# Second sweep: splitting the reused weights into float32r words over the first two batches, with the matching start-up order of loads and left-hand sums

A Trainium2 kernel in Tile, reviewed for correctness before it was run.

## The reference

~~~python
import numpy as np
import jax
import jax.numpy as jnp
def _softmax(x, axis=-1):
    return jax.nn.softmax(x, axis=axis)
def _gelu(x):
    return jax.nn.gelu(x, approximate=True)
def _silu(x):
    return jax.nn.silu(x)
def _sigmoid(x):
    return jax.nn.sigmoid(x)
def _layernorm(x, axis=-1, eps=1e-5):
    m = jnp.mean(x, axis=axis, keepdims=True)
    v = jnp.var(x, axis=axis, keepdims=True)
    return (x - m) / jnp.sqrt(v + eps)
def _scatter_add(tgt, idx, src, axis=0):
    return tgt.at[idx].add(src)
def _segment_sum(src, seg, n):
    return jax.ops.segment_sum(src, seg, n)
kernel_name = 'mk_adj_preln_d1_adj_768_5037e4'
def setup_inputs(seed: int = 0):
    np.random.seed(seed)
    _w = jnp.asarray
    def _rec_inputs():
        import jax
        import jax.numpy as jnp
        _gk = jax.random.key(seed)
        x = -0.001003 + 1 * jax.random.normal(jax.random.fold_in(_gk, 1), (64, 256, 768), jnp.float32)
        _a = jax.random.bernoulli(jax.random.fold_in(_gk, 2), 0.015625, (64, 256, 256))
        adj = _a.astype(jnp.int32)
        return x, adj
    x, adj = _rec_inputs()
    def _L0_gnn_setup():
        import jax, jax.numpy as jnp
        import numpy as np
        B, L, H = (8, 256, 768)
        R = 128
        NUM_REL = 80
        NUM_BASE = NUM_REL // 2
        key = jax.random.key(seed)
        ks = jax.random.split(key, 12)
        s = 0.02
        E = jax.random.normal(ks[3], (NUM_REL, R), jnp.float32) * s
        E = E.at[0].set(0.0)
        return {'hidden_states': jax.random.normal(ks[0], (B, L, H), jnp.float32), 'heads': jax.random.randint(ks[1], (B, L, L), 0, 2), 'rels': jax.random.randint(ks[2], (B, L, L), 0, NUM_BASE), 'E': E, 'Wadj': jax.random.normal(ks[4], (H, H), jnp.float32) * s, 'badj': jnp.zeros((H,), jnp.float32), 'Wrev': jax.random.normal(ks[5], (H, H), jnp.float32) * s, 'brev': jnp.zeros((H,), jnp.float32), 'Wself': jax.random.normal(ks[6], (H, H), jnp.float32) * s, 'bself': jnp.zeros((H,), jnp.float32), 'Wr': jax.random.normal(ks[7], (H, R), jnp.float32) * s, 'br': jnp.zeros((H,), jnp.float32), 'Wrr': jax.random.normal(ks[8], (H, R), jnp.float32) * s, 'brr': jnp.zeros((H,), jnp.float32)}
    _L0_gnn_all = _L0_gnn_setup()
    _L0_gnn_in = {k: v for k, v in _L0_gnn_all.items() if k in ('E', 'Wadj', 'badj', 'Wrev', 'brev', 'Wself', 'bself', 'Wr', 'br', 'Wrr', 'brr', )}
    del _L0_gnn_all
    return {
        "x": x,
        "adj": adj,
        "L0_gnn_E": _L0_gnn_in["E"],
        "L0_gnn_Wadj": _L0_gnn_in["Wadj"],
        "L0_gnn_badj": _L0_gnn_in["badj"],
        "L0_gnn_Wrev": _L0_gnn_in["Wrev"],
        "L0_gnn_brev": _L0_gnn_in["brev"],
        "L0_gnn_Wself": _L0_gnn_in["Wself"],
        "L0_gnn_bself": _L0_gnn_in["bself"],
        "L0_gnn_Wr": _L0_gnn_in["Wr"],
        "L0_gnn_br": _L0_gnn_in["br"],
        "L0_gnn_Wrr": _L0_gnn_in["Wrr"],
        "L0_gnn_brr": _L0_gnn_in["brr"],
    }
def reference(x, adj, L0_gnn_E, L0_gnn_Wadj, L0_gnn_badj, L0_gnn_Wrev, L0_gnn_brev, L0_gnn_Wself, L0_gnn_bself, L0_gnn_Wr, L0_gnn_br, L0_gnn_Wrr, L0_gnn_brr):
    import jax
    import jax.numpy as jnp
    def _L0_gnn_ref(hidden_states, heads, rels, E, Wadj, badj, Wrev, brev, Wself, bself, Wr, br, Wrr, brr):
        import jax, jax.numpy as jnp
        import numpy as np
        B, L, H = (8, 256, 768)
        R = 128
        NUM_REL = 80
        NUM_BASE = NUM_REL // 2
        hs = hidden_states
        adj = heads.astype(hs.dtype)
        radj = jnp.swapaxes(adj, 1, 2)
        deg = adj.sum(-1)
        rdeg = radj.sum(-1)
        deg_c = jnp.where(deg > 0, deg, 1.0)
        rdeg_c = jnp.where(rdeg > 0, rdeg, 1.0)
        ctx = jnp.matmul(adj, hs @ Wadj.T + badj) / deg_c[..., None]
        ctx = ctx + jnp.matmul(radj, hs @ Wrev.T + brev) / rdeg_c[..., None]
        ctx = ctx + hs @ Wself.T + bself
        agg = jnp.einsum('bij,bijr->bir', adj, E[rels])
        rel = agg @ Wr.T + br * deg[..., None]
        rr = jnp.swapaxes(rels, 1, 2) + NUM_BASE
        rr = jnp.where(rr > NUM_BASE, rr, 0)
        ragg = jnp.einsum('bij,bijr->bir', radj, E[rr])
        rel = rel + ragg @ Wrr.T + brr * rdeg[..., None]
        return ctx + rel
    h = jnp.maximum(_layernorm(x, axis=-1), 0.0)
    x = x + _L0_gnn_ref(h, adj, adj, L0_gnn_E, L0_gnn_Wadj, L0_gnn_badj, L0_gnn_Wrev, L0_gnn_brev, L0_gnn_Wself, L0_gnn_bself, L0_gnn_Wr, L0_gnn_br, L0_gnn_Wrr, L0_gnn_brr)
    return x
~~~

## The kernel before

This version passed the check below.

~~~python
from contextlib import ExitStack
import concourse.bass as bass
import concourse.tile as tile
from concourse import mybir
from concourse.bass import ts
from concourse.masks import make_identity
from concourse._compat import with_exitstack
F32 = mybir.dt.float32
F32R = mybir.dt.float32r
BF16 = mybir.dt.bfloat16
I32 = mybir.dt.int32
AF = mybir.ActivationFunctionType
ALU = mybir.AluOpType
AX = mybir.AxisListType
P = 128
EPS = 1e-5
NMEAN, RSTD, RDEG, RRDEG = 8, 9, 10, 11
FIRST = -4096
STEP = 4096.0
PRODUCTS = {
    5: ("b0+b1", "+10"),
    7: ("a1+a2", "+22"),
    9: ("a0+a2", "+20"),
    15: ("b1+b2", "+11"),
    10: ("b2-a1", "+22 -11"),
    11: ("a1", "-12 +22 +10"),
    2: ("a2+b2", "+21 -01 -22"),
    3: ("a1+b1", "+12 -02 -11"),
    8: ("a1+b0+b1", "+02 -10"),
    6: ("a0+a2+b2", "+01 -20"),
    4: ("b2", "+21 -11 -20"),
    14: ("a0+a1+b0+b1", "-02"),
    12: ("a0+a2+b0+b2", "-01"),
    13: ("a0", "-00 +20 +02"),
    1: ("b0", "-00 +10 +01"),
}
LEFT1 = {
    "b0+b1": ("b0", ALU.add, "b1", "t0"),
    "b2-a1": ("b2", ALU.subtract, "a1", "t1"),
    "a1+b1": ("a1", ALU.add, "b1", "t2"),
    "a1+b0+b1": ("a1+b1", ALU.add, "b0", "b0"),
    "a0+a1+b0+b1": ("a0", ALU.add, "a1+b0+b1", "b1"),
    "a2+b2": ("a2", ALU.add, "b2", "a2"),
}
LEFT2 = {
    "a0+a2": ("a0", ALU.add, "a2", "a0"),
    "a1+a2": ("a1", ALU.add, "a2", "a1"),
    "a0+a2+b2": ("a0+a2", ALU.add, "b2", "a2"),
    "b1+b2": ("b1", ALU.add, "b2", "b1"),
    "a0+a2+b0+b2": ("b0", ALU.add, "a0+a2+b2", "a0+a2"),
}
ROWS = ((0, 1, None), (1, 2, None), (0, None, 2), (0, 2, 0), (1, None, 1), (1, 1, 0))
ORDER1 = (
    (5, "y", None, ((1, 1, 0),)),
    (10, "z", None, ((1, 1, 2),)),
    (8, "y", None, ((1, 1, 2),)),
    (11, "w", None, ((-1, 0, 2),)),
    (14, "y", 2, ((-1, 0, 2),)),
    (3, "w", 1, ((1, 1, 2),)),
    (13, "y", 3, ((-1, 0, 0),)),
    (2, "z", 0, ((1, 0, 1),)),
)
ORDER2 = (
    (7, "v", None, None),
    (9, "x", None, ((1, 0, 0),)),
    (15, "u", None, None),
    (7, "v", None, ((1, 0, 1, 2),)),
    (6, "x", None, ((1, 0, 1),)),
    (15, "u", None, ((1, 1, 1, 2),)),
    (4, "t", None, None),
    (12, "x", 4, ((-1, 1, 1),)),
    (4, "t", None, ((-1, 0, 1), (1, 1, 1))),
    (9, "x", None, None),
    (1, "x", 5, ((-1, 1, 0),)),
)
WORDS = {9: (5, 10), 7: (8, 11), 15: (14, 3), 4: (13, 2)}
LEFT_WORDS = (("x", "t0"), ("a", "a", "t1"), ("adj", "row", "t2"))
@with_exitstack
def kernel_body(
    ctx: ExitStack,
    tc: tile.TileContext,
    x: bass.AP,
    x_t: bass.AP,
    adj: bass.AP,
    e_t: bass.AP,
    wadj_t: bass.AP,
    wrev_t: bass.AP,
    wself_t: bass.AP,
    wr_t: bass.AP,
    wrr_t: bass.AP,
    bias: bass.AP,
    out: bass.AP,
):
    nc = tc.nc
    B, L, H = x.shape
    NREL = e_t.shape[1]
    NBASE = NREL // 2
    C = L // P
    F = H // P
    HO = H // 2
    NB = H // 3
    NROW = 5
    x_v = x.rearrange("b (c p) d -> b p c d", p=P)
    xt_v = x_t.rearrange("b (f p) i -> b p f i", p=P)
    adj_v = adj.rearrange("b (c p) s j -> b p c s j", p=P)
    out_v = out.rearrange("b (c p) d -> b p c d", p=P)
    const = ctx.enter_context(tc.tile_pool(name="const", bufs=1))
    ident = const.tile([P, P], F32, name="ident")
    make_identity(nc, ident)
    ones = const.tile([P, 1], F32, name="ones")
    nc.vector.memset(ones, 1.0)
    half = const.tile([P, C], F32, name="half")
    nc.vector.memset(half, -0.5)
    others = const.tile([P, B], F32, name="others")
    flag = const.tile([1, 1], I32, name="flag")
    def main_path(main: ExitStack):
        pool1 = main.enter_context(tc.tile_pool(name="pool1", bufs=1))
        pool2 = main.enter_context(tc.tile_pool(name="pool2", bufs=2))
        pool3 = main.enter_context(tc.tile_pool(name="pool3", bufs=3))
        dram = main.enter_context(tc.tile_pool(name="dram", bufs=3, space=bass.MemoryType.DRAM))
        kept = main.enter_context(tc.tile_pool(name="kept", bufs=1, space=bass.MemoryType.DRAM))
        ps3 = main.enter_context(tc.tile_pool(name="ps3", bufs=3, space=bass.MemoryType.PSUM))
        ps2 = main.enter_context(tc.tile_pool(name="ps2", bufs=2, space=bass.MemoryType.PSUM))
        ps1 = main.enter_context(tc.tile_pool(name="ps1", bufs=1, space=bass.MemoryType.PSUM))
        W = {n: pool1.tile([P, F, NB], F32, name=f"w{n}") for n in PRODUCTS}
        rows = pool1.tile([P, len(ROWS), NB], F32R, name="rows")
        hilo = pool1.tile([P, 2, C, H], F32R, tag="hilo", name="hilo")
        xT = pool1.tile([P, F, L], F32, tag="xT", name="xT")
        tok = [pool1.tile([P, C, NROW], F32, name=f"tok{i}") for i in range(2)]
        cols = [pool1.tile([P, C, 64], F32, name=f"cols{i}") for i in range(2)]
        def load_weights(products):
            for n in products:
                right = PRODUCTS[n][1]
                k, o = int(right[1]), int(right[2])
                v = (wadj_t, wrev_t, wself_t)[k].rearrange("(f p) o -> p f o", p=P)
                nc.sync.dma_start(W[n], v[:, :, ts(o, NB)])
        single = {right[1:]: n for n, (_, right) in PRODUCTS.items() if len(right) == 3}
        turned = set()
        def turn(n):
            if PRODUCTS[n][1][0] == "-" and n not in turned:
                nc.scalar.activation(W[n], W[n], AF.Copy, scale=-1.0)
                turned.add(n)
        def combine_weights(n, eng):
            first, *others = PRODUCTS[n][1].split()
            if not others:
                turn(n)
            for k, other in enumerate(others):
                m = single[other[1:]]
                turn(m)
                if other[0] == PRODUCTS[m][1][0]:
                    if first[0] == "-" and k == 0:
                        eng.tensor_tensor(W[n], W[m], W[n], op=ALU.subtract)
                    else:
                        eng.tensor_tensor(W[n], W[n], W[m], op=ALU.add)
                else:
                    assert first[0] == "+" or k > 0
                    eng.tensor_tensor(W[n], W[n], W[m], op=ALU.subtract)
        R = {}
        def load_rows():
            sizes = {"full": len(ROWS) * NB, "brow": H, "pick": 2 * P, "eT": NREL}
            work = pool2.tile([P, sum(sizes.values())], F32, tag="X", name="rows_work")
            wr = pool2.tile([P, 2, H], F32, tag="Xs", name="rows_wr")
            at = 0
            for n, size in sizes.items():
                R[n] = work[:, at : at + size]
                at += size
            for k in range(2):
                R[f"wr{k}"] = wr[:, k, :]
            nc.gpsimd.memset(work[:, : at - NREL], 0.0)
            R["full"] = R["full"].rearrange("p (k n) -> p k n", n=NB)
            R["pick"] = R["pick"].rearrange("p (k n) -> p k n", n=P)
            brow = R["brow"]
            nc.sync.dma_start(R["eT"], e_t)
            nc.sync.dma_start(R["wr0"], wr_t)
            nc.sync.dma_start(R["wr1"], wrr_t)
            for q in range(4):
                nc.sync.dma_start(brow[q * 32 : q * 32 + NROW, :], bias)
        def prepare_rows():
            eT, brow, pick = (R[n] for n in ("eT", "brow", "pick"))
            wr = R["wr0"], R["wr1"]
            for k, at in ((0, 1), (1, NBASE + 1)):
                to = pick[:, k, :].rearrange("p (q r) -> p q r", q=4)[:, :, 3 + k]
                nc.scalar.activation(to, eT[:, at : at + 1].to_broadcast([P, 4]), AF.Copy)
            for n in range(2):
                pr = ps2.tile([P, 512], F32, tag="pa", name=f"pr{n}")
                for k in range(2):
                    nc.tensor.matmul(pr[:, :HO], pick[:, k, :], wr[k][:, ts(n, HO)], start=(k == 0), stop=(k == 1))
                nc.vector.tensor_add(brow[:, ts(n, HO)], brow[:, ts(n, HO)], pr[:, :HO])
        def place_rows():
            brow, full = R["brow"], R["full"]
            hi = W[1].bitcast(F32R)
            for c in range(C):
                at = slice(c * 64, (c + 1) * 64)
                for k, (of, plus, minus) in enumerate(ROWS):
                    if of == c and minus is None:
                        nc.scalar.activation(full[at, k, :], brow[at, ts(plus, NB)], AF.Copy)
                    elif of == c and plus is None:
                        nc.scalar.activation(full[at, k, :], brow[at, ts(minus, NB)], AF.Copy, scale=-1.0)
                    elif of == c:
                        nc.gpsimd.tensor_tensor(
                            full[at, k, :], brow[at, ts(plus, NB)], brow[at, ts(minus, NB)], op=ALU.subtract
                        )
            nc.scalar.activation(hi, full, AF.Copy)
            nc.gpsimd.tensor_tensor(rows, full, hi.bitcast(F32), op=ALU.subtract)
            for q in (0, 2):
                at = slice(q * 32, (q + 1) * 32)
                nc.scalar.activation(rows[at], hi[at].bitcast(F32), AF.Copy)
        S = [{} for _ in range(B)]
        def load_x(b):
            s = S[b]
            s["x"] = pool1.tile([P, C, H], F32, tag="x", name=f"x_{b}")
            nc.sync.dma_start(s["x"], x_v[b])
        def load_adj(b):
            s = S[b]
            s["adj"] = pool1.tile([P, C, 2, L], I32, tag="adj", name=f"adj_{b}")
            nc.sync.dma_start(s["adj"], adj_v[b])
        def load_xt(b):
            s = S[b]
            nc.sync.dma_start(xT, xt_v[b])
        def load_sums(b, sweep):
            s = S[b]
            s["o"] = pool2.tile([P, C, H], F32, tag="o", name=f"o{sweep}_{b}")
            nc.sync.dma_start(s["o"], x_v[b] if sweep == 1 else s["sums"])
        def store_sums(b, c, sweep):
            s = S[b]
            if sweep == 1 and "sums" not in s:
                s["sums"] = kept.tile([P, C, H], F32, name=f"sums_{b}")
            to = s["sums"] if sweep == 1 else out_v[b]
            nc.sync.dma_start(to[:, c, :], s["o"][:, c, :])
        def degrees(b):
            s = S[b]
            t = tok[b % 2]
            s["a"] = pool2.tile([P, C, 2, L], F32R, tag="a", name=f"a_{b}")
            s["squares"] = pool2.tile([P, C], F32, tag="squares", name=f"squares_{b}")
            for c in range(C):
                for k in range(2):
                    nc.scalar.activation(s["a"][:, c, k, :], s["adj"][:, c, k, :], AF.Copy, accum_out=t[:, c, 4 - k : 5 - k])
                junk = pool1.tile([P, L], BF16, tag="junk", name=f"junk_{b}_{c}")
                nc.scalar.activation(junk, s["adj"][:, c, 1, :], AF.Square, accum_out=s["squares"][:, c : c + 1])
        def statistics(b):
            s = S[b]
            t, v = tok[b % 2], cols[b % 2]
            stats = pool2.tile([P, C, 2, 6], F32, tag="stats", name=f"stats_{b}")
            for c in range(C):
                for n in range(2):
                    nc.vector.bn_stats(stats[:, c, n, :], s["x"][:, c, ts(n, HO)])
                nc.vector.bn_aggr(v[:, c, NMEAN : RSTD + 1], stats[:, c, :, :])
            nc.vector.tensor_scalar(v[:, :, RSTD], v[:, :, RSTD], EPS, None, op0=ALU.add)
            nc.gpsimd.tensor_tensor(v[:, :, RSTD], v[:, :, RSTD], half, op=ALU.pow)
            nc.vector.tensor_scalar(v[:, :, NMEAN], v[:, :, NMEAN], -1.0, None, op0=ALU.mult)
            rest = pool2.tile([P, C], F32, tag="rest", name=f"rest_{b}")
            nc.vector.scalar_tensor_tensor(
                rest, s["squares"], 1.0, t[:, :, 3], op0=ALU.mult, op1=ALU.subtract, accum_out=others[:, b : b + 1]
            )
            nc.vector.tensor_scalar(t[:, :, 0:2], t[:, :, 3:5], 0.0, None, op0=ALU.is_gt)
            nc.vector.tensor_scalar(v[:, :, RDEG : RRDEG + 1], t[:, :, 3:5], 1.0, None, op0=ALU.max)
            nc.vector.reciprocal(v[:, :, RDEG : RRDEG + 1], v[:, :, RDEG : RRDEG + 1])
            to = v.rearrange("p c (k r) -> p c k r", k=2)[:, :, :, :NROW]
            nc.vector.tensor_copy(to, t.unsqueeze(2).to_broadcast([P, C, 2, NROW]))
        def spread(b):
            s = S[b]
            v = cols[b % 2]
            pt = ps1.tile([P, P], F32, tag="pt", name=f"pt_{b}")
            nc.tensor.transpose(pt, v.rearrange("p c k -> p (c k)"), ident)
            line = pool2.tile([P, P], F32, tag="line", name=f"line_{b}")
            nc.scalar.activation(line, pt, AF.Copy)
            s["tokT"] = pool3.tile([P, P], F32R, tag="tokT", name=f"tokT_{b}")
            nc.scalar.activation(s["tokT"], line, AF.Copy)
            d = dram.tile([4, C, P], F32, tag="d", name=f"d_{b}")
            for c in range(C):
                nc.sync.dma_start(d[:, c, :], line[c * 64 + NMEAN : c * 64 + RRDEG + 1, :])
            s["row"] = pool1.tile([P, 4, L], F32, tag="row", name=f"row_{b}")
            nc.sync.dma_start(
                s["row"].rearrange("p k i -> p (k i)"), d.rearrange("k c p -> (k c p)").partition_broadcast(P)
            )
            s["line"] = kept.tile([P, P], F32, name=f"kept_line_{b}")
            nc.sync.dma_start(s["line"], line)
        def normalise(b, c, last):
            s = S[b]
            v = cols[b % 2]
            rstd = v[:, c, RSTD : RSTD + 1]
            hx, hi, lo = (v[:, c, :] for v in (s["x"], hilo[:, 0], hilo[:, 1]))
            if last:
                nc.vector.scalar_tensor_tensor(lo, hx, rstd, hi.bitcast(F32), op0=ALU.mult, op1=ALU.subtract)
            else:
                nc.scalar.activation(hx, hx, AF.Relu, bias=v[:, c, NMEAN : NMEAN + 1])
                nc.scalar.activation(hi, hx, AF.Copy, scale=rstd)
        def new_left(b, sweep):
            s = S[b]
            third = sweep == 2 and b % 3 == 0 and b > 0
            s["X"] = (pool1 if third else pool2).tile(
                [P, F, 2, L], F32, tag="hilo" if third else "X", name=f"X{sweep}_{b}"
            )
            s["Xs"] = (pool1 if third else pool2).tile([P, F, L], F32, tag="xT" if third else "Xs", name=f"Xs{sweep}_{b}")
            s["L"] = {f"{'ab'[c]}{k}": s["X"][:, :, k, ts(c, P)] for c in range(C) for k in range(2)}
            s["L"] |= {f"{'ab'[c]}2": s["Xs"][:, :, ts(c, P)] for c in range(C)}
        def store_left(b):
            s = S[b]
            for n, many in (("X", 2), ("Xs", 1)):
                s["kept_" + n] = kept.tile([P, F, many, L], F32, name=f"kept_{n}_{b}")
                nc.scalar.dma_start(s["kept_" + n], s[n] if many > 1 else s[n].unsqueeze(2))
        def self_features(b):
            s = S[b]
            row = s["row"]
            parts = ((nc.gpsimd, 0, F),) if b > 0 else ((nc.gpsimd, 0, F // 2), (nc.vector, F // 2, F))
            for eng, f0, f1 in parts:
                for k, op in ((0, ALU.add), (1, ALU.mult)):
                    v = xT[:, f0:f1, :]
                    eng.tensor_tensor(v, v, row[:, k : k + 1, :].to_broadcast([P, f1 - f0, L]), op=op)
            nc.scalar.activation(s["Xs"], xT, AF.Relu)
        def aggregate(b, f):
            s = S[b]
            pa = ps2.tile([P, 512], F32, tag="pa", name=f"pa_{b}_{f}")
            k = 0
            for c in range(C):
                for part in range(2):
                    nc.tensor.matmul(
                        pa, hilo[:, part, c, ts(f, P)], s["a"][:, c, :, :].rearrange("p s i -> p (s i)"),
                        start=(k == 0), stop=(k == 2 * C - 1),
                    )
                    k += 1
            nc.vector.tensor_mul(
                s["X"][:, f, :, :].rearrange("p s i -> p (s i)"), pa, s["row"][:, 2:4, :].rearrange("p s i -> p (s i)")
            )
        def combine_left(b, name, eng=None):
            L = S[b]["L"]
            x, op, y, home = {**LEFT1, **LEFT2}[name]
            if home in L:
                L[name] = L[home]
            else:
                L[name] = pool1.tile([P, F, P], F32, tag=home, name=f"{name}_{b}")
            (eng or nc.gpsimd).tensor_tensor(L[name], L[x], L[y], op=op)
        left_words, right_words = {}, {}
        def split_left(b, n):
            value = S[b]["L"][PRODUCTS[n][0]]
            words = []
            for tag in LEFT_WORDS[len(left_words) % 3]:
                many = 2 if tag == "x" else 1
                pool = pool2 if tag == "a" else pool1
                t = pool.tile([P, many, F, P], F32R, tag=tag, name=f"words{len(words)}_{n}_{b}")
                words += [t[:, k] for k in range(many)]
            top = pool2.tile([P, F, P], F32, tag="top", name=f"top{n}_{b}")
            nc.vector.tensor_scalar(top.bitcast(I32), value.bitcast(I32), FIRST, None, op0=ALU.bitwise_and)
            nc.scalar.activation(words[0], top, AF.Copy)
            nc.vector.tensor_tensor(words[1], value, top, op=ALU.subtract)
            nc.vector.scalar_tensor_tensor(words[2], words[1].bitcast(F32), -STEP, top, op0=ALU.mult, op1=ALU.add)
            left_words[b, n] = words
        def split_right(n):
            work = pool1.tile([P, 2, F, NB], F32, tag="hilo", name=f"work{n}")
            top, rest = work[:, 0], work[:, 1]
            nc.vector.tensor_scalar(top.bitcast(I32), W[n].bitcast(I32), FIRST, None, op0=ALU.bitwise_and)
            nc.gpsimd.tensor_tensor(rest, W[n], top, op=ALU.subtract)
            first, others, diff = (
                pool1.tile([P, F, NB], F32R, tag=f"w{m}", name=f"w{n}_{k}")
                for k, m in enumerate((WORDS[n][0], n, WORDS[n][1]))
            )
            nc.scalar.activation(first, top, AF.Copy)
            nc.scalar.activation(others, rest, AF.Copy, scale=STEP)
            nc.vector.scalar_tensor_tensor(diff, top, -1.0 / STEP, rest, op0=ALU.mult, op1=ALU.add)
            right_words[n] = first, others, diff
        def product_first(b, n, ps):
            l, r = left_words[b, n], right_words[n]
            for k in range(2):
                for f in range(F):
                    nc.tensor.matmul(
                        ps, l[k][:, f, :], r[k][:, f, :], start=(k == 0 and f == 0), stop=(k == 1 and f == F - 1)
                    )
            nc.scalar.activation(ps, ps, AF.Copy, scale=1.0 + 1.0 / STEP)
        def product(b, n, ps, start, row=None):
            words = (b, n) in left_words
            if words:
                l, r, start = left_words[b, n][2], right_words[n][2], False
            else:
                l, r = S[b]["L"][PRODUCTS[n][0]], W[n]
            for f in range(F):
                nc.tensor.matmul(
                    ps, l[:, f, :], r[:, f, :], start=(start and f == 0), stop=(row is None and f == F - 1),
                    skip_group_check=not start,
                )
            if row is not None:
                nc.tensor.matmul(ps, S[b]["tokT"], rows[:, row, :], start=False, stop=True, skip_group_check=not start)
        def add_out(b, ps, sign, c, n, many=1):
            o = S[b]["o"][:, c, n * NB : (n + many) * NB]
            if many > 1:
                o = o.rearrange("p (k n) -> p k n", k=many)
                ps = ps.unsqueeze(1).to_broadcast([P, many, NB])
            if sign > 0:
                nc.vector.tensor_add(o, o, ps)
            else:
                nc.vector.tensor_sub(o, o, ps)
        def multiply(b, n, bank, row, reads, sweep):
            banks = S[b].setdefault(f"banks{sweep}", {})
            if reads is None and (b, n) not in left_words:
                return
            start = bank not in banks
            if start:
                pool, tag = (ps1, "xy"[b % 2] if bank == "x" else bank) if bank in ("x", "y") else (ps3, "q")
                banks[bank] = pool.tile([P, 512], F32, tag=tag, name=f"{bank}{sweep}_{b}")[:, :NB]
            if reads is None:
                product_first(b, n, banks[bank])
                return
            product(b, n, banks[bank], start, row)
            for read in reads:
                add_out(b, banks[bank], *read)
        def flag_others():
            total = pool1.tile([P, 1], F32, name="total")
            nc.vector.tensor_reduce(total, others, AX.X, ALU.add)
            pf = ps1.tile([P, P], F32, tag="pt", name="pf")
            nc.tensor.matmul(pf[:1, :1], total, ones[:, :1], start=True, stop=True)
            nc.vector.tensor_scalar(flag, pf[:1, :1], 1.0, None, op0=ALU.min)
        def start():
            load_x(0)
            load_adj(0)
            load_xt(0)
            load_weights((5,))
            degrees(0)
            statistics(0)
            spread(0)
            load_rows()
            load_weights((10, 15, 8))
            load_adj(1)
            load_sums(0, 1)
            for c in range(C):
                normalise(0, c, False)
                normalise(0, c, True)
            load_x(1)
            load_weights((7, 11, 14, 3, 13, 9, 2, 12))
            new_left(0, 1)
            self_features(0)
            for f in range(F):
                aggregate(0, f)
            prepare_rows()
            load_xt(1)
            store_left(0)
            degrees(1)
            load_adj(2)
            combine_left(0, "b0+b1")
            combine_left(0, "b2-a1", nc.vector)
            combine_left(0, "a1+b1")
            combine_left(0, "a1+b0+b1")
            combine_weights(10, nc.vector)
        def first_step(k):
            if k == 0:
                turn(14)
            if k < len(ORDER1) - 2 and ORDER1[k + 2][0] != 14:
                combine_weights(ORDER1[k + 2][0], nc.vector)
            if k == 1:
                statistics(1)
            if k == 2:
                place_rows()
                spread(1)
            if k == 3:
                for c in range(C):
                    normalise(1, c, False)
                    normalise(1, c, True)
                load_x(2)
        def others_of_step(M, A, N, k):
            if A is not None:
                if k == 0:
                    new_left(A, 1)
                    self_features(A)
                for f in ((0, 1), (2, 3), (4,), (5,))[k] if 0 <= k < 4 else ():
                    aggregate(A, f)
                if k == 3:
                    store_left(A)
            if N is not None:
                if k == 0:
                    degrees(N)
                if k == 1:
                    statistics(N)
                    load_xt(N)
                if k == 2 and N + 1 < B:
                    load_adj(N + 1)
                if k == 3:
                    spread(N)
                if k == 4:
                    for c in range(C):
                        normalise(N, c, False)
                if k in (5, 6):
                    normalise(N, k - 5, True)
                if k == 6 and N + 1 < B:
                    load_x(N + 1)
        def step1(t):
            M, A, N = t, t + 1, t + 2
            A, N = (b if b < B else None for b in (A, N))
            wait = {0: 4, 1: 2}.get(t, 0)
            if A is not None:
                load_sums(A, 1)
            for k, product_of in enumerate(ORDER1):
                if t == 0:
                    first_step(k)
                if k == 2:
                    combine_left(M, "a0+a1+b0+b1")
                if k == 3:
                    combine_left(M, "a2+b2")
                multiply(M, *product_of, 1)
                for at in range(k, k + 1 if k + 1 < len(ORDER1) else k + 1 + wait):
                    others_of_step(M, A, N, at - wait)
                if t == B - 1 and k == 2:
                    flag_others()
                    load_sums(0, 2)
                    front2(0)
                if k == 5:
                    store_sums(M, 1, 1)
            if t == 1:
                for n in (12, 6, 4, 1):
                    combine_weights(n, nc.vector)
            if A is not None:
                for name in ("b0+b1", "b2-a1", "a1+b1", "a1+b0+b1"):
                    combine_left(A, name)
            store_sums(M, 0, 1)
        def front2(b):
            s = S[b]
            new_left(b, 2)
            nc.scalar.dma_start(s["X"], s["kept_X"])
            nc.scalar.dma_start(s["Xs"], s["kept_Xs"][:, :, 0, :])
            line = pool2.tile([P, P], F32, tag="line", name=f"line2_{b}")
            nc.sync.dma_start(line, s["line"])
            s["line2"] = line
        def step2(t):
            M, A = t, t + 1
            s = S[M]
            if A < B:
                load_sums(A, 2)
            if M > 0 and M + 2 < B:
                front2(M + 2)
            if M == 0:
                front2(1)
            s["tokT"] = pool3.tile([P, P], F32R, tag="tokT", name=f"tokT2_{M}")
            nc.scalar.activation(s["tokT"], s["line2"], AF.Copy)
            for k, (n, *how) in enumerate(ORDER2):
                b = A if (n, how[-1]) == (9, None) else M
                if k == (2 if M == 0 else 0):
                    combine_left(M, "a0+a2+b0+b2")
                if k == 0 and A < B:
                    ahead2(A)
                if b < B:
                    multiply(b, n, *how, 2)
                if M == 0 and n in WORDS and how[-1] is not None:
                    split_right(n)
                if k == 1 and M > 0:
                    split_left(M, 4)
                if A < B and k in (3, 5, 8):
                    split_left(A, {3: 9, 5: 7, 8: 15}[k])
                if how[-1] and n == 4:
                    store_sums(M, 0, 2)
            store_sums(M, 1, 2)
            if M == 0 and B > 2:
                front2(2)
        def ahead2(b):
            for name in ("a0+a2", "a1+a2", "a0+a2+b2", "b1+b2"):
                combine_left(b, name)
        nc.scalar.activation(half[:, :1], half[:, :1], AF.Copy)
        for i in range(2):
            nc.vector.memset(tok[i], 1.0)
            nc.vector.memset(cols[i], 0.0)
        start()
        for t in range(B):
            step1(t)
            if t == 0:
                load_weights((6, 4, 1))
        ahead2(0)
        for t in range(B):
            step2(t)
    def general_path(sub: ExitStack):
        pool1 = sub.enter_context(tc.tile_pool(name="g1", bufs=1))
        psum = sub.enter_context(tc.tile_pool(name="gp", bufs=2, space=bass.MemoryType.PSUM))
        w_sb = [pool1.tile([P, F, H], F32, name=f"g_w{i}") for i in range(3)]
        for t, src in zip(w_sb, (wadj_t, wrev_t, wself_t)):
            nc.sync.dma_start(t, src.rearrange("(f p) o -> p f o", p=P))
        brow = pool1.tile([NROW, H], F32, name="g_brow")
        nc.sync.dma_start(brow, bias)
        eT = pool1.tile([P, NREL], F32, name="g_eT")
        nc.sync.dma_start(eT, e_t)
        wide = pool1.tile([P, P], F32, name="g_ones")
        nc.vector.memset(wide, 1.0)
        ew = pool1.tile([NREL, 2, H], F32, name="g_ew")
        for s, src in enumerate((wr_t, wrr_t)):
            w = pool1.tile([P, H], F32, name=f"g_wr{s}")
            nc.sync.dma_start(w, src)
            for n in range(2):
                pe = psum.tile([P, 512], F32, tag="po", name=f"g_pe{s}{n}")
                nc.tensor.matmul(pe[:NREL, :HO], eT, w[:, ts(n, HO)], start=True, stop=True)
                nc.vector.tensor_copy(ew[:, s, ts(n, HO)], pe[:NREL, :HO])
        with tc.For_i(0, B, 1) as b:
            x_sb = pool1.tile([P, C, H], F32, name="g_x")
            nc.sync.dma_start(x_sb, x_v[b])
            adj_sb = pool1.tile([P, C, 2, L], I32, name="g_adj")
            nc.sync.dma_start(adj_sb, adj_v[b])
            val = pool1.tile([P, C, 2, L], F32, name="g_val")
            nc.vector.tensor_copy(val, adj_sb)
            stats = pool1.tile([P, C, 2, 6], F32, name="g_stats")
            mv = pool1.tile([P, C, 2], F32, name="g_mv")
            h = pool1.tile([P, C, H], F32, name="g_h")
            for c in range(C):
                for n in range(2):
                    nc.vector.bn_stats(stats[:, c, n, :], x_sb[:, c, ts(n, HO)])
                nc.vector.bn_aggr(mv[:, c, :], stats[:, c, :, :])
            nc.vector.tensor_scalar(mv[:, :, 1], mv[:, :, 1], EPS, None, op0=ALU.add)
            nc.gpsimd.tensor_tensor(mv[:, :, 1], mv[:, :, 1], half, op=ALU.pow)
            for c in range(C):
                nc.vector.tensor_scalar(
                    h[:, c, :], x_sb[:, c, :], mv[:, c, 0:1], 0.0, op0=ALU.subtract, op1=ALU.max
                )
                nc.vector.tensor_scalar(h[:, c, :], h[:, c, :], mv[:, c, 1:2], None, op0=ALU.mult)
            tok = pool1.tile([P, C, NROW], F32, name="g_tok")
            nc.vector.memset(tok, 1.0)
            for k in range(2):
                nc.vector.tensor_reduce(tok[:, :, 4 - k], val[:, :, k, :], AX.X, ALU.add)
            nc.vector.tensor_scalar(tok[:, :, 0:2], tok[:, :, 3:5], 0.0, None, op0=ALU.is_gt)
            nc.vector.scalar_tensor_tensor(
                tok[:, :, 0:2], tok[:, :, 3:5], 0.0, tok[:, :, 0:2], op0=ALU.min, op1=ALU.add
            )
            tokT = pool1.tile([NROW, L], F32, name="g_tokT")
            for c in range(C):
                pt = psum.tile([P, 512], F32, tag="pt", name=f"g_pt{c}")
                nc.tensor.transpose(pt[:NROW, :P], tok[:, c, :], ident)
                nc.vector.tensor_copy(tokT[:, ts(c, P)], pt[:NROW, :P])
            pd = psum.tile([P, 512], F32, tag="pt", name="g_pd")
            for c in range(C):
                nc.tensor.matmul(
                    pd, wide, val[:, c].rearrange("p s i -> p (s i)"), start=(c == 0), stop=(c == C - 1)
                )
            rdeg = pool1.tile([P, 2 * L], F32, name="g_rdeg")
            nc.vector.tensor_scalar(rdeg, pd, 0.0, None, op0=ALU.is_le)
            nc.vector.scalar_tensor_tensor(rdeg, pd, 0.0, rdeg, op0=ALU.max, op1=ALU.add)
            nc.vector.reciprocal(rdeg, rdeg)
            left = pool1.tile([P, F, 3, L], F32, name="g_left")
            for f in range(F):
                pa = psum.tile([P, 512], F32, tag="pt", name=f"g_pa{f}")
                for c in range(C):
                    nc.tensor.matmul(
                        pa, h[:, c, ts(f, P)], val[:, c].rearrange("p s i -> p (s i)"),
                        start=(c == 0), stop=(c == C - 1),
                    )
                nc.vector.tensor_mul(left[:, f, 0:2, :].rearrange("p s i -> p (s i)"), pa, rdeg)
                ph = psum.tile([P, 512], F32, tag="po", name=f"g_ph{f}")
                for c in range(C):
                    nc.tensor.transpose(ph[:, ts(c, P)], h[:, c, ts(f, P)], ident)
                nc.vector.tensor_copy(left[:, f, 2, :], ph[:, :L])
            junk = pool1.tile([P, L], F32, name="g_junk")
            idx = pool1.tile([P, C, 2, L], F32, name="g_idx")
            for c in range(C):
                fwd, ifwd = val[:, c, 1, :], idx[:, c, 1, :]
                rev, irev = val[:, c, 0, :], idx[:, c, 0, :]
                nc.vector.tensor_scalar(ifwd, fwd, 0.0, float(NREL), op0=ALU.is_lt, op1=ALU.mult)
                nc.vector.tensor_add(ifwd, ifwd, fwd)
                nc.vector.tensor_scalar(ifwd, ifwd, 0.0, float(NREL - 1), op0=ALU.max, op1=ALU.min)
                nc.vector.tensor_scalar(irev, rev, float(NBASE), float(NREL - 1), op0=ALU.add, op1=ALU.min)
                nc.vector.scalar_tensor_tensor(irev, rev, 0.0, irev, op0=ALU.is_gt, op1=ALU.mult)
            sums = pool1.tile([P, NREL], F32, name="g_sums")
            sumsT = pool1.tile([NREL, 2, L], F32, name="g_sumsT")
            for s in range(2):
                for c in range(C):
                    for k in range(NREL):
                        nc.vector.scalar_tensor_tensor(
                            junk, idx[:, c, 1 - s, :], float(k), val[:, c, 1 - s, :], op0=ALU.is_equal, op1=ALU.mult,
                            accum_out=sums[:, k : k + 1],
                        )
                    ps = psum.tile([P, 512], F32, tag="pt", name=f"g_ps{s}{c}")
                    nc.tensor.transpose(ps[:NREL, :P], sums, ident)
                    nc.vector.tensor_copy(sumsT[:, s, ts(c, P)], ps[:NREL, :P])
            for c in range(C):
                for n in range(2):
                    terms = [(tokT[:, ts(c, P)], brow)]
                    terms += [(sumsT[:, s, ts(c, P)], ew[:, s, :]) for s in range(2)]
                    terms += [(left[:, f, s, ts(c, P)], w_sb[s][:, f, :]) for f in range(F) for s in range(3)]
                    po = psum.tile([P, 512], F32, tag="po", name=f"g_po{c}{n}")
                    for k, (lhsT, w) in enumerate(terms):
                        nc.tensor.matmul(
                            po[:, :HO], lhsT, w[:, ts(n, HO)], start=(k == 0), stop=(k == len(terms) - 1)
                        )
                    o = x_sb[:, c, ts(n, HO)]
                    nc.vector.tensor_add(o, po[:, :HO], o)
            nc.sync.dma_start(out_v[b], x_sb)
    with ExitStack() as main:
        with tc.manual_schedule():
            main_path(main)
    any_other = nc.values_load(flag[0:1, 0:1])
    with tc.If(any_other > 0), ExitStack() as sub:
        general_path(sub)
_PRE = "L0_gnn_"
_TRANSPOSED = ("E", "Wadj", "Wrev", "Wself", "Wr", "Wrr")
_ROWS = ("badj", "brev", "bself", "br", "brr")
def kernel(**inputs):
    import numpy as _np
    import concourse.bacc as _bacc
    import concourse.tile as _tile
    from concourse import mybir as _mybir
    from concourse.bass_utils import run_bass_kernel_spmd as _run
    x, adj = _np.asarray(inputs["x"]), _np.asarray(inputs["adj"])
    given = {
        "x": x,
        "x_t": x.transpose(0, 2, 1),
        "adj": _np.stack([adj.transpose(0, 2, 1), adj], axis=2),
        **{n: _np.asarray(inputs[_PRE + n]).T for n in _TRANSPOSED},
        "bias": _np.stack([_np.asarray(inputs[_PRE + n]) for n in _ROWS]),
    }
    nc = _bacc.Bacc("TRN2", target_bir_lowering=False, num_devices=1)
    arrays, args = {}, []
    for name, a in given.items():
        a = _np.ascontiguousarray(a)
        arrays[f"in_{name}_dram"] = a
        args.append(nc.dram_tensor(f"in_{name}_dram", a.shape, _mybir.dt.from_np(a.dtype), kind="ExternalInput").ap())
    args.append(nc.dram_tensor("out_0_dram", x.shape, _mybir.dt.float32, kind="ExternalOutput").ap())
    with _tile.TileContext(nc) as tc:
        kernel_body(tc, *args)
    r = _run(nc, [arrays], core_ids=[0])
    return r.results[0]["out_0_dram"]
~~~

## The change

The second sweep multiplies most batches with weights cut into three float32r words, and until now all the cutting happened during batch 0. This version spreads the work. Batch 0 makes the first word and the difference word in slots freed by sweep 1, batch 1 makes the scaled remainder over the full weight, and both batches multiply with the full fp32 weights. The word path therefore begins with batch 2. The prefetch of batch 3, the in-place left-hand sums and the left splits move to fit, and the remainder subtraction leaves GpSimd for VectorE.

~~~diff
--- before.py
+++ after.py
@@ -344,33 +344,34 @@
             nc.scalar.activation(words[0], top, AF.Copy)
             nc.vector.tensor_tensor(words[1], value, top, op=ALU.subtract)
             nc.vector.scalar_tensor_tensor(words[2], words[1].bitcast(F32), -STEP, top, op0=ALU.mult, op1=ALU.add)
             left_words[b, n] = words
-        def split_right(n):
-            work = pool1.tile([P, 2, F, NB], F32, tag="hilo", name=f"work{n}")
+        def split_right(n, k):
+            work = pool1.tile([P, 2, F, NB], F32, tag="hilo", name=f"work{n}_{k}")
             top, rest = work[:, 0], work[:, 1]
-            nc.vector.tensor_scalar(top.bitcast(I32), W[n].bitcast(I32), FIRST, None, op0=ALU.bitwise_and)
-            nc.gpsimd.tensor_tensor(rest, W[n], top, op=ALU.subtract)
-            first, others, diff = (
-                pool1.tile([P, F, NB], F32R, tag=f"w{m}", name=f"w{n}_{k}")
-                for k, m in enumerate((WORDS[n][0], n, WORDS[n][1]))
-            )
-            nc.scalar.activation(first, top, AF.Copy)
-            nc.scalar.activation(others, rest, AF.Copy, scale=STEP)
-            nc.vector.scalar_tensor_tensor(diff, top, -1.0 / STEP, rest, op0=ALU.mult, op1=ALU.add)
-            right_words[n] = first, others, diff
+            names = [(f"w{m}", f"w{n}_{i}") for i, m in enumerate((*WORDS[n], n))]
+            tiles = [pool1.tile([P, F, NB], F32R, tag=t, name=m) for t, m in (names[:2] if k == 0 else names[2:])]
+            right_words.setdefault(n, []).extend(tiles)
+            if k == 0:
+                nc.vector.tensor_scalar(top.bitcast(I32), W[n].bitcast(I32), FIRST, None, op0=ALU.bitwise_and)
+                nc.scalar.activation(tiles[0], top, AF.Copy)
+            nc.vector.tensor_tensor(rest, W[n], top if k == 0 else right_words[n][0].bitcast(F32), op=ALU.subtract)
+            if k == 0:
+                nc.vector.scalar_tensor_tensor(tiles[1], top, -1.0 / STEP, rest, op0=ALU.mult, op1=ALU.add)
+            else:
+                nc.scalar.activation(tiles[0], rest, AF.Copy, scale=STEP)
         def product_first(b, n, ps):
             l, r = left_words[b, n], right_words[n]
             for k in range(2):
                 for f in range(F):
                     nc.tensor.matmul(
-                        ps, l[k][:, f, :], r[k][:, f, :], start=(k == 0 and f == 0), stop=(k == 1 and f == F - 1)
+                        ps, l[k][:, f, :], r[2 * k][:, f, :], start=(k == 0 and f == 0), stop=(k == 1 and f == F - 1)
                     )
             nc.scalar.activation(ps, ps, AF.Copy, scale=1.0 + 1.0 / STEP)
         def product(b, n, ps, start, row=None):
             words = (b, n) in left_words
             if words:
-                l, r, start = left_words[b, n][2], right_words[n][2], False
+                l, r, start = left_words[b, n][2], right_words[n][1], False
             else:
                 l, r = S[b]["L"][PRODUCTS[n][0]], W[n]
             for f in range(F):
                 nc.tensor.matmul(
@@ -521,33 +522,33 @@
             M, A = t, t + 1
             s = S[M]
             if A < B:
                 load_sums(A, 2)
-            if M > 0 and M + 2 < B:
+            if M > 1 and M + 2 < B:
                 front2(M + 2)
             if M == 0:
                 front2(1)
             s["tokT"] = pool3.tile([P, P], F32R, tag="tokT", name=f"tokT2_{M}")
             nc.scalar.activation(s["tokT"], s["line2"], AF.Copy)
             for k, (n, *how) in enumerate(ORDER2):
                 b = A if (n, how[-1]) == (9, None) else M
-                if k == (2 if M == 0 else 0):
+                if k == (2 if M < 2 else 0):
                     combine_left(M, "a0+a2+b0+b2")
-                if k == 0 and A < B:
+                if k == (3 if M == 0 else 0) and A < B:
                     ahead2(A)
                 if b < B:
                     multiply(b, n, *how, 2)
-                if M == 0 and n in WORDS and how[-1] is not None:
-                    split_right(n)
-                if k == 1 and M > 0:
+                if M < 2 and n in WORDS and how[-1] is not None:
+                    split_right(n, M)
+                if k == 1 and M > 1:
                     split_left(M, 4)
-                if A < B and k in (3, 5, 8):
+                if 1 < A < B and k in (3, 5, 8):
                     split_left(A, {3: 9, 5: 7, 8: 15}[k])
                 if how[-1] and n == 4:
                     store_sums(M, 0, 2)
             store_sums(M, 1, 2)
-            if M == 0 and B > 2:
-                front2(2)
+            if M < 2 and M + 2 < B:
+                front2(M + 2)
         def ahead2(b):
             for name in ("a0+a2", "a1+a2", "a0+a2+b2", "b1+b2"):
                 combine_left(b, name)
         nc.scalar.activation(half[:, :1], half[:, :1], AF.Copy)
~~~

## The check

The check is the build for the chip, then a run in the instruction-level simulator with its race detector on. The run must end, and the outputs must be finite and agree with the reference within bounds. The ways it can end:

A. it passes
B. a data race: two accesses to the same memory (SBUF, PSUM or DRAM) that nothing orders, a PSUM bank conflict among them
C. a semaphore race: a wait that different increments can meet, or an increment or clear that is not ordered with a wait and can change what the wait sees
D. deadlock or hang: instructions wait on each other for ever, whether the build finds the cycle, the simulator stops, or the run times out
E. NaN or inf turns up in an output or on the way
F. wrong values: finite, but they differ from the reference by more than the check allows
G. a read of memory that was never written or still holds another tile's data, or an access out of bounds
H. the build refuses the kernel: no space, an operand or instruction that the hardware rules do not allow, or a check of the builder such as low-precision accumulation
I. the chip stops the program with an error

## The review, before the run

**Weight slots (least trusted place).** `split_right(n, 1)` writes a new tile under tag `w{n}`, the slot that `W[n]` occupies. A later read of `W[n]` could be a slot cycle.
- In step 1 the products with W[9], W[7], W[15] and W[4] come at k=1, 3, 5 and 8. Each split follows its `multiply` in the same trip.
- Afterwards every product needs `(b, n) in left_words` for b ≥ 2. Keys (2,9), (2,7) and (2,15) are made at M=1, k=3, 5, 8, and (2,4) at M=2, k=1. Later batches repeat this.
- The k=9 entry at M=1 runs `product_first(2, 9)`, when `right_words[9]` already has three entries. At M=0 it returns early because (1,9) is absent.
- The new tile is requested before the last read of `W[n]` in the `tensor_tensor`. The slot is taken only at the `activation` that follows, so this is safe. The passing version already did the same with `line`: `front2` requests and writes a third `line2` tile before `tokT` reads the oldest.
- Slots w5, w10, w8, w11, w14, w3, w13 and w2 hold sweep-1 weights. Their last readers are sweep-1 products and `combine_weights` at t ≤ 1.

**Word order.** The list is now [first, diff, others]. `r[2 * k]` picks entries 0 and 2, and `right_words[n][1]` picks diff. With left words T, R, T−S·R and right words t, S·r, r−t/S, the sum (1+1/S)(Tt+S·Rr)+(T−S·R)(r−t/S) equals (T+R)(t+r). In stage 1, `rest` subtracts the stored first word, which is the masked top copied to float32r.

**The `hilo` slot (one buffer, 12288 bytes for every user).** The order is sweep-1 `hilo`, four `work{n}_0`, four `work{n}_1`, then X2_3. Previously `front2(3)` ran at the start of step 1, which would now hold the slot before the stage-1 work tiles. `M > 1` removes that call and `M < 2` puts it at the end of step 1, after the k=8 split. In stage 1 `top` is neither written nor read.

**Prefetch coverage.** Batches 0, 1, 2, 3, 4… each get exactly one `front2`. X2_4 takes X2_1's slot after step 1. `line2_4` waits on SP for the `tokT2_2` activation, and ScalarE does not wait on that DMA. This is the relation the old version had.

**In-place left sums.** `a0+a2+b0+b2` overwrites `a0+a2`. Batch 1 now reads `a0+a2` directly in product 9 at k=1, and the combination moved to k=2 for `M < 2`. For M ≥ 2 the last reader is `split_left(M, 9)` in the previous step, so k=0 stays right. `ahead2(1)` at M=0, k=3 still precedes step 1, and nothing in step 0 reads its results now.

**Left word slots.** The rotation over `LEFT_WORDS` starts with (2,9) instead of (1,9), so it is the same pattern one batch later. (2,4) reuses x/t0 after product 9 at M=2, k=1, and (3,9) reuses a/a/t1 after product 7 at k=3. The first users replace finished sweep-1 tiles.

**PSUM.** x2_1 is first written at M=1, k=1 in tag `y`. x2_2 is written at k=9 in tag `x`, freed by x2_0. v, u and t rotate through three `q` buffers. Batch 1 follows batch 0's start flags, with the first product of each bank opening the group. As the Trainium skill's PSUM page says, that start clears the accumulate state of the whole bank, and no other open group shares the bank.

**Engine order.** VectorE may stall at `split_left(2, 9)` on `ahead2(2)`, which waits for X2_2's DMA. That DMA waits only for step-0 readers, so no cycle forms.

**Dtypes and legality.** The F32R outputs come from the same ScalarE and VectorE operations as before. Bitcasts of whole tiles were already in use. No new tag or larger tile appears, and tile names stay unique.

**End of range.** `1 < A < B` and `b < B` hold off A=64.

Chances: A 92%, B 1%, C 0.5%, D 3%, E 0.5%, F 1.5%, G 1%, H 0.5%, I 0%.

Forecast: A.

## The result

The version passed the check. It also gave the right result on a Trainium2 chip.

## An earlier try

An earlier version of this change gave wrong values:

~~~text
output 0 (64, 256, 768): relative error 4.910e-02 (under 2e-2 is asked for); farthest at (1, 172, 130): -1.9796473979949951 for 0.24865210056304932
~~~

From that version to this one:

~~~diff
--- before.py
+++ after.py
@@ -531,7 +531,7 @@
             nc.scalar.activation(s["tokT"], s["line2"], AF.Copy)
             for k, (n, *how) in enumerate(ORDER2):
                 b = A if (n, how[-1]) == (9, None) else M
-                if k == (2 if M == 0 else 0):
+                if k == (2 if M < 2 else 0):
                     combine_left(M, "a0+a2+b0+b2")
                 if k == (3 if M == 0 else 0) and A < B:
                     ahead2(A)
~~~

## Which parts matter

Each of these was run through the same check:

- the change without its part at lines 366 to 366 (from `ps, l[k][:, f, :], r[k][:, f, :], start=(k == 0 and f == 0), stop=(k =`) of the kernel before: passed the check
- the change without its part at lines 372 to 372 (from `l, r, start = left_words[b, n][2], right_words[n][2], False`) of the kernel before: gave wrong values ("output 0 (64, 256, 768): relative error 2.939e-01 (under 2e-2 is asked for); farthest at (28, 125, 314): -0.9001330137252808 for 1.654254674911499")

## Why

**In-place left sums.** `LEFT2` gives `"a0+a2+b0+b2": ("b0", ALU.add, "a0+a2+b2", "a0+a2")`, so forming that sum overwrites the tile that holds `a0+a2`.
- Product 9 of batch 1 comes at k = 1 of step M = 1. `(1, 9)` is not in `left_words`, because `1 < A < B` skips A = 1, so it reads `a0+a2` itself.
- `if k == (2 if M < 2 else 0):` puts the overwrite at k = 2, after that read.
- The earlier try differed only here. With `M == 0` the overwrite came at k = 0 of step 1, and product 9 multiplied the wrong sum.
- Its farthest element, (1, 172, 130), fits. It is in batch 1, with c = 1 and n = 0 (172 ≥ 128, 130 < 256). Bank `x` accumulates products 9, 6, 12 and 1, and its last read is `(-1, 1, 0)`, that same block.
- Write and read were ordered, so this was a plain wrong value.
- For M ≥ 2 the last reader of `a0+a2` is `split_left(M, 9)` in step M − 1, so k = 0 stays right.

**Word order.** `right_words[n]` is now t, r − t/S, S·r, with S = 4096. The left words are T, R, T − S·R. The two changed indices weigh very differently.
- `right_words[n][1]` picks r − t/S for the third product. The mask keeps 11 fraction bits, so r is below 2^-11 of t and S·r can reach 2t. Taking entry 2 can add an error as large as the product itself. The run without this part gave relative error 2.939e-01, farthest in batch 28, which uses words.
- `r[2 * k]` picks S·r to go with R. Taking entry 1 loses R·S·r, below 4096·2^-22 = 2^-10 of T·t, and adds at most about 2^-23 of T·t. That is under 2e-2, and the run without this part passed. By the algebra the index is right; the check does not require it.

**Weight slots.** `split_right(n, 1)` puts S·r in the slot of `W[n]`. It runs at step 1, after `multiply` in the same trip, and its `tensor_tensor` reads `W[n]` before the `activation` first writes the new tile. All batches from 2 on have left words, first made for batch 2 at A = 2, k = 3, 5, 8 and at M = 2, k = 1, and for each later batch at the same trips, so none reads `W[n]` for n in 9, 7, 15, 4 again.

**The `hilo` slot.** In sweep 2 it is first written in the order `work{n}_0`, `work{n}_1`, then X2_3. `if M > 1 and M + 2 < B:` drops the call at the start of step 1, and `if M < 2 and M + 2 < B:` makes it after the last split.
- Had `front2(3)` stayed first, X2_3 would hold the slot at least through `split_left(3, 9)` in step 2.
- The work tile of step 1 would then wait on VectorE for a release that depends on a later VectorE instruction: a cycle (not run).

**What is not settled.** No run removed the `front2` moves, the move of `ahead2(1)` to k = 3, or the change of the subtraction's engine.

Stage 1 subtracts `right_words[n][0].bitcast(F32)` where the old code subtracted `top`. Both are equal only if the float32r copy keeps all the masked bits. Since the loss of the whole R·S·r term passes, the check is too coarse to show a small difference there.

## On a chip

A simulator pass alone leaves open how the chip's TensorE and its float32r copies round the three words. One run on a Trainium2 chip is reported right, but no error figure is given for it; on the rounding itself this rests on nothing shown.

## The review in hindsight

The forecast of A was right. The deciding step was "Batch 1 now reads `a0+a2` directly in product 9 at k=1, and the combination moved to k=2 for `M < 2`": the earlier try shows that this one condition separates a right result from a wrong one.

Three weaknesses remain. "Weight slots (least trusted place)" ranked slot order above the in-place sums, and the chances gave wrong values 1.5% against 3% for deadlock, though the one earlier failure shown was a wrong value from an overwritten sum.

The "Word order" paragraph proved the identity but gave no sizes. With the 12-bit mask and S = 4096, R·S·r is under 2^-10 of the product, so a slip from `r[2 * k]` to `r[k]` passes, while one from `right_words[n][1]` to `right_words[n][2]` does not; both were run.

It also said the first word "is the masked top copied to float32r" without asking whether that copy keeps every bit.

## What to carry to other kernels

When a batch is moved from a prepared copy back to the original operand, find every in-place write that destroys that operand and check that it now comes after the new reader. Where the framework orders the write and the read, such a slip raises no race report and can show only as wrong values; the batch and block of the worst element can point at it.

When words of a split product change places, compute the size of each cross term. A passing run tells little about terms smaller than the tolerance, so those must be checked by algebra.
